# A change to a kernel

A Trainium2 kernel in raw Bass. Each change is traced through the code before it is run; then its result is given, and at the end why.

## The inputs

The reference program's inputs, by name, type and shape:

~~~text
L0_attn_a_hidden_states: float32 [8, 1024, 256]
L0_attn_a_mu_x: float32 [256]
L0_attn_a_W_x1: float32 [160, 256]
L0_attn_a_W_x2: float32 [256, 160]
L0_attn_a_x_bias: float32 [5, 256]
L0_attn_a_W_r: float32 [128, 256]
L0_attn_a_W_k: float32 [128, 256]
L0_attn_a_W_v: float32 [256, 256]
L0_attn_a_W_g: float32 [256, 256]
L0_attn_a_A_w: float32 [64, 256]
L0_attn_a_B_w: float32 [128, 64]
L0_attn_a_b_w: float32 [128]
L0_attn_a_bonus: float32 [4, 32]
L0_attn_a_gn_weight: float32 [256]
L0_attn_a_gn_bias: float32 [256]
L0_attn_a_W_o: float32 [256, 256]
L0_attn_b_Wqkv: float32 [256, 768]
L0_attn_b_bqkv: float32 [768]
L0_attn_b_Wout: float32 [256, 256]
L0_attn_b_bout: float32 [256]
L0_ffn_fast_b: float32 [16, 16]
L0_ffn_w_fc: float32 [1024, 256]
L0_ffn_w_proj: float32 [256, 1024]
L0_ffn_u: float32 [1024, 16]
L0_ffn_v: float32 [16, 256]
L0_ffn_gate: float32 []
~~~

## The kernel

This version passes the check below. Parts that the changes do not touch are left out, as marked.

~~~python
import math
from contextlib import ExitStack
import numpy as np
from concourse import mybir
F32 = mybir.dt.float32
F32R = mybir.dt.float32r
ALU = mybir.AluOpType
ACT = mybir.ActivationFunctionType
AX = mybir.AxisListType
P = 128
BATCH, SEQ, DIM = 8, 1024, 256
KT = DIM // P
TOKENS = BATCH * SEQ
TILES = TOKENS // P
BANK = 512
CHUNK = BANK
CT = CHUNK // P
CHUNKS = TOKENS // CHUNK
EPS = 1e-5
HEADS_A, KD, VD, LOWRANK, GATERANK, MIXES = 4, 128, 256, 32, 64, 5
HK, HV = KD // HEADS_A, VD // HEADS_A
SUB = 32
DIAG = 6
TREE = 7
HIDDEN, RANK = 1024, 16
HT = HIDDEN // P
HEADS, HD, GROUP = 16, 16, 4
GROUPS = HEADS // GROUP
QB = SEQ // P
HALVES = SEQ // BANK
MAIN = 3 * HD
BIASROWS = 4 * QB
SHIFTROW = 96
STACK = SHIFTROW + 2
def round12(a):
    m, e = np.frexp(np.asarray(a, np.float64))
    return np.ldexp(np.rint(m * 4096) / 4096, e).astype(np.float32)
def hi_lo(a):
    hi = round12(a)
    return hi, round12(a - hi)
def slopes():
    start = 2 ** (-2 ** (-(math.log2(HEADS) - 3)))
    return np.asarray([start ** i for i in range(HEADS)], dtype=np.float32)
SLOPE_LO = [h for h in range(HEADS) if hi_lo(slopes()[h])[1] != 0]
# ... lines 45 to 58 left out
    kbias, diag = [], []
# ... lines 60 to 68 left out
    def __init__(self, sem):
        self.sem, self.items, self.count, self.reached = sem, [], 0, {}
    def do(self, issue):
        self.items.append([issue, None, 0])
    def wait(self, *tokens):
        for sem, value in tokens:
            if self.reached.get(sem.name, 0) < value:
                self.reached[sem.name] = value
                self.items.append([None, sem, value])
    def mark(self):
        last = self.items[-1]
        if last[1] is None:
            self.count += 1
            last[1], last[2] = self.sem, 1
            self.marked = (self.sem, self.count)
        return self.marked
    def emit(self, engine):
        for issue, sem, value in self.items:
# ... lines 87 to 94 left out
    def __init__(self, sem):
        self.sem, self.count = sem, 0
    def start(self, queue, out, in_):
        self.count += 16
        queue.items.append([lambda e: e.dma_start(out, in_), self.sem, 16])
        return (self.sem, self.count)
class Slot:
    def __init__(self, buf):
        self.buf, self.read = buf, ()
class Ring:
    def __init__(self, bufs):
        self.slots, self.n = [Slot(b) for b in bufs], 0
    def take(self):
        self.n += 1
        return self.slots[(self.n - 1) % len(self.slots)]
def matmul(pe, out, lhsT, rhs, start=True, stop=True, tile=None):
    if tile is None:
        pe.do(lambda e: e.matmul(out, lhsT, rhs, start=start, stop=stop))
    else:
        pe.do(lambda e: e.matmul(out, lhsT, rhs, start=start, stop=stop, tile_position=tile))
def transpose(pe, out, in_, ident):
    pe.do(lambda e: e.transpose(out, in_, ident))
def activation(act, out, in_, func, bias=0.0, scale=1.0):
    act.do(lambda e: e.activation(out, in_, func, bias=bias, scale=scale))
def copy(q, out, in_):
    q.do(lambda e: e.tensor_copy(out, in_))
def act_copy(act, out, in_):
    act.do(lambda e: e.activation(out, in_, ACT.Copy))
def tensor2(q, out, a, b, op):
    q.do(lambda e: e.tensor_tensor(out, a, b, op))
def scalar2(q, out, in_, s1, s2, op0, op1):
    q.do(lambda e: e.tensor_scalar(out, in_, s1, s2, op0, op1))
def scalar1(q, out, in_, s1, op0):
    q.do(lambda e: e.tensor_scalar(out, in_, s1, None, op0))
def fused(dve, out, in0, scalar, in1, op0, op1):
    dve.do(lambda e: e.scalar_tensor_tensor(out=out, in0=in0, scalar=scalar, in1=in1, op0=op0, op1=op1))
def reduce(dve, out, in_, op, negate=False, absolute=False):
    dve.do(lambda e: e.tensor_reduce(out, in_, axis=AX.X, op=op, negate=negate, apply_absolute_value=absolute))
def memset(q, out, value):
    q.do(lambda e: e.memset(out, value))
def spread(ap, n):
    return ap.unsqueeze(len(ap.shape)).to_broadcast(list(ap.shape) + [n])
def words(ap):
    return ap.bitcast(F32)
def together(*steps):
    steps = [s for s in steps if s is not None]
    while steps:
        for s in list(steps):
            if next(s, steps) is steps:
                steps.remove(s)
class Core:
    def __init__(self, nc, ctx):
        self.nc = nc
        sem = lambda n: ctx.enter_context(nc.semaphore(n))
        self.pe, self.act, self.dve = Queue(sem("pe_done")), Queue(sem("act_done")), Queue(sem("dve_done"))
        self.pool, self.sp = Queue(sem("pool_done")), Queue(sem("sp_done"))
        self.banks = ctx.enter_context(nc.psum_tensor("banks", [P, 8, BANK], F32))
    def run(self):
        with self.nc.Block() as block:
            block.sync(self.sp.emit)
            block.tensor(self.pe.emit)
            block.scalar(self.act.emit)
            block.vector(self.dve.emit)
            block.gpsimd(self.pool.emit)
class Normalizer:
    def __init__(self, core, sb, name, tiles):
        self.core, self.tiles = core, tiles
        self.stats = sb(f"{name}_stats", [P, tiles, 6])
        self.mean_var = sb(f"{name}_mean_var", [P, tiles, 2])
        self.rstd = sb(f"{name}_rstd", [P, tiles])
        self.minus_half = sb(f"{name}_minus_half", [P, tiles])
        memset(core.pool, self.minus_half[:, :], -0.5)
        self.ready = core.pool.mark()
        self.applied = ()
    def statistics(self, x, first, arrived):
        dve, pool = self.core.dve, self.core.pool
        dve.wait(*arrived, *self.applied)
        for i in range(self.tiles):
            dve.do(lambda e, i=i: e.bn_stats(self.stats[:, i, :], x[:, first + i, :]))
        dve.wait(dve.mark())
        for i in range(self.tiles):
            dve.do(lambda e, i=i: e.bn_aggr(self.mean_var[:, i, :], self.stats[:, i, :]))
        pool.wait(self.ready, dve.mark())
        scalar1(pool, self.rstd[:, :], self.mean_var[:, :, 1], EPS, ALU.add)
        pool.wait(pool.mark())
        tensor2(pool, self.rstd[:, :], self.rstd[:, :], self.minus_half[:, :], ALU.pow)
        return pool.mark()
    def scale(self, out, x, first, i):
        scalar2(self.core.dve, out, x[:, first + i, :], self.mean_var[:, i, 0:1], self.rstd[:, i:i + 1],
                ALU.subtract, ALU.mult)
def recurrent_mixer(core, x, x_dram, d):
    nc, pe, act, dve, pool, sp, banks = core.nc, core.pe, core.act, core.dve, core.pool, core.sp, core.banks
    with ExitStack() as ctx:
        sb = lambda n, s, dt=F32: ctx.enter_context(nc.sbuf_tensor("a_" + n, s, dt))
        lane = lambda n: Lane(ctx.enter_context(nc.semaphore("a_" + n)))
        C2 = 2 * SUB
        ident, mask = sb("ident", [P, P]), sb("mask", [P, DIAG * SUB])
        mu_x, x_bias = sb("mu_x", [P, KT]), sb("x_bias", [P, MIXES, KT])
        w_x1 = sb("w_x1", [P, KT, 2 * P])
        w_x2 = sb("w_x2", [P, MIXES, DIM])
        w_r, w_k = sb("w_r", [P, KT, KD]), sb("w_k", [P, KT, KD])
        w_v, w_g, w_o = sb("w_v", [P, KT, VD]), sb("w_g", [P, KT, VD]), sb("w_o", [P, KT, DIM])
        w_a, w_b = sb("w_a", [P, KT, GATERANK]), sb("w_b", [GATERANK, KD])
        b_w, bonus = sb("b_w", [P, 1]), sb("bonus", [P, 1])
        gn_w, gn_b = sb("gn_w", [P, VD]), sb("gn_b", [P, VD])
        xn = Ring([sb(f"xn{i}", [P, DIM]) for i in range(4)])
        xn_t = [sb(f"xn_t{i}", [P, KT, 1 + CHUNK]) for i in range(2)]
        delta = sb("delta", [P, KT, CHUNK])
        z = sb("z", [P, 2, CHUNK])
# ... lines 204 to 211 left out
        k_bonus = sb("k_bonus", [P, CHUNK])
        v = [sb(f"v{i}", [P, CT, VD]) for i in range(2)]
        g_tanh = sb("g_tanh", [P, CT, VD])
        gate = [sb(f"gate{i}", [P, CT, VD]) for i in range(2)]
        masked = sb("masked", [P, HEADS_A, DIAG * SUB])
        diag = sb("diag", [P, HEADS_A, SUB])
        pair = Ring([sb(f"pair{i}", [P, HEADS_A, P]) for i in range(2)])
        k_tok = Ring([sb(f"k_tok{i}", [P, P]) for i in range(2)])
        state = [sb(f"state{i}", [P, VD]) for i in range(2)]
        o = sb("o", [P, CT, VD])
        o_sq = sb("o_sq", [P, CT, VD])
        o_t = sb("o_t", [P, KT, CHUNK])
        sums, rstd, half = sb("sums", [P, CT * HEADS_A]), sb("rstd", [P, CT * HEADS_A]), sb("half", [P, CT * HEADS_A])
        weights, x_lanes = lane("weights"), [lane(f"x{c}") for c in range(CHUNKS)]
        for w in (w_x1, w_x2):
            memset(pool, w[:], 0.0)
        sp.wait(pool.mark())
        tiled = lambda ap: ap.rearrange("(k p) n -> p k n", p=P)
        column = lambda ap: ap.rearrange("(p a) -> p a", a=1)
        x_view = x_dram.rearrange("b (t p) c -> p (b t) c", p=P)
        x_here = []
        def load_x(c):
            x_here.append(x_lanes[c].start(sp, x[:, c * CT:(c + 1) * CT, :], x_view[:, c * CT:(c + 1) * CT, :]))
        load_x(0)
        weights.start(sp, ident[:, :], d["c_ident"])
        weights.start(sp, mu_x[:, :], d["mu_x"])
# ... lines 238 to 247 left out
        weights.start(sp, mask[:, :], d["c_mask"])
        weights.start(sp, gn_w[:, :], d["gn_weight"].partition_broadcast(P))
        loaded = weights.start(sp, gn_b[:, :], d["gn_bias"].partition_broadcast(P))
        for c in range(1, CHUNKS):
            load_x(c)
        for s in pair.slots:
            memset(pool, s.buf[:], 0.0)
        for s in state:
# ... lines 256 to 258 left out
        norm = Normalizer(core, sb, "norm", CT)
        for e in (pe, act, dve, pool):
            e.wait(loaded, zeroed)
        bank = lambda i: banks[:, i, :]
        front, back = Ring([bank(0), bank(1)]), Ring([bank(2), bank(3)])
        products = Slot(banks[:, 4:8, :])
        done = {}
        got = lambda what, c: done.get((what, c), ())
        def prepare(c):
            par, first = c % 2, c * CT
            xt, q0, k0, dec = xn_t[par], q[par], k[par], decay[par]
            rstd_done = norm.statistics(x, first, [x_here[c]])
            dve.wait(rstd_done)
            slots = []
            for i in range(CT):
                s = xn.take()
                dve.wait(*s.read)
                norm.scale(s.buf[:, :], x, first, i)
                slots.append((s, dve.mark()))
            norm.applied = (dve.mark(),)
            yield
# ... lines 280 to 329 left out
            def project(w, s, mixed, rows=P):
                b = front.take()
                pe.wait(mixed, *b.read)
                for kt in range(KT):
                    matmul(pe, b.buf[0:rows, :], w[:, kt, :], s.buf[:, kt, :], kt == 0, kt == KT - 1)
                s.read = (pe.mark(),)
                return b, pe.mark()
# ... lines 337 to 362 left out
            for n, w in ((3, w_v), (4, w_g)):
                s, mixed = mix_in(n)
                yield
                for half_chunk in range(CT // 2):
# ... lines 367 to 380 left out
                    else:
                        act.wait(pe.mark(), *got("gated", c - 1))
                        activation(act, g_tanh[:, two, :], bank2, ACT.Tanh, scale=0.5)
                        dve.wait(act.mark(), *got("out", c - 2))
                        fused(dve, gate[par][:, two, :], g_tanh[:, two, :], 1.0, bank2, ALU.add, ALU.mult)
                        b.read = (dve.mark(),)
                if n == 3:
                    done["v", c] = (act.mark(),)
                    yield
            done["mus", c] = (pe.mark(),)
            done["gated", c] = (dve.mark(),)
            done["mixed", c] = (pool.mark(), dve.mark())
        def recur(c):
            par, first = c % 2, c * CT
            qs, ks = [q[par]] + q_up[1:], [k[par]] + k_up[1:]
            dec = decay[par]
            offset = [0]
# ... lines 398 to 422 left out
                yield
            levelled = [stepped, key, kept, ready[0]]
            pe.wait(*levelled, *got("v", c))
            for i in range(CT):
                tok = i * P
                first_of_sequence = (c * CT + i) % QB == 0
                now, then = (c * CT + i) % 2, (c * CT + i + 1) % 2
                pe.wait(*products.read)
                for part in range(DIAG):
                    kk, qq = (k_bonus, qs[0]) if part == 0 else (ks[part - 1], qs[part - 1])
# ... lines 433 to 450 left out
                b = back.take()
                pe.wait(*b.read)
                transpose(pe, b.buf[:, 0:P], ks[TREE][:, tok:tok + P], ident[:, :])
                kt_slot = k_tok.take()
                act.wait(pe.mark(), *kt_slot.read)
                act_copy(act, kt_slot.buf[:, :], b.buf[:, 0:P])
                k_turned = act.mark()
                b.read = (k_turned,)
                s = pair.take()
                dve.wait(multiplied, *got("summed", 0))
                tensor2(dve, masked[:, :, :], products.buf[:, :, 0:off],
                        mask[:, :].unsqueeze(1).to_broadcast([P, HEADS_A, off]), ALU.mult)
                dve.wait(dve.mark(), *got("placed", 0))
                reduce(dve, diag[:, :, :], masked[:, :, :].rearrange("p h (l t) -> p h t l", l=DIAG), ALU.add)
                summed = dve.mark()
                done["summed", 0] = (summed,)
                act.wait(multiplied, summed, *s.read)
                act_copy(act, s.buf[0:SUB, :, SUB:C2], products.buf[0:SUB, :, off:off + SUB])
                act_copy(act, s.buf[C2:C2 + SUB, :, C2 + SUB:P], products.buf[C2:C2 + SUB, :, off:off + SUB])
                act_copy(act, s.buf[0:C2, :, C2:P], products.buf[0:C2, :, off + SUB:off + SUB + C2])
                products.read = (summed, act.mark())
                for j in range(P // SUB):
                    act_copy(act, s.buf[j * SUB:(j + 1) * SUB, :, j * SUB:(j + 1) * SUB],
                             diag[j * SUB:(j + 1) * SUB, :, :])
                placed = act.mark()
                done["placed", 0] = (placed,)
                yield
                b = back.take()
                pe.wait(*b.read, *got("state", 0))
                if not first_of_sequence:
                    matmul(pe, b.buf[:, 0:VD], qs[TREE][:, tok:tok + P], state[now][:, :], True, False)
                pe.wait(placed)
                for h in range(HEADS_A):
                    matmul(pe, b.buf[:, h * HV:(h + 1) * HV], s.buf[:, h, :], v[par][:, i, h * HV:(h + 1) * HV],
                           first_of_sequence, first_of_sequence or h == HEADS_A - 1)
                s.read = (pe.mark(),)
                act.wait(pe.mark(), *got("o_read", c - 1))
                act_copy(act, o[:, i, :], b.buf[:, 0:VD])
                o_read_out = act.mark()
                b.read = (o_read_out,)
                b = back.take()
                pe.wait(k_turned, *b.read)
                for h in range(HEADS_A):
                    r = h * HK
                    matmul(pe, b.buf[r:r + HK, 0:HV], kt_slot.buf[:, r:r + HK], v[par][:, i, h * HV:(h + 1) * HV],
                           tile=(0, r))
                kt_slot.read = (pe.mark(),)
                dve.wait(pe.mark())
                for h in range(HEADS_A):
                    r, cols = h * HK, slice(h * HV, (h + 1) * HV)
                    if first_of_sequence:
                        copy(dve, state[then][r:r + HK, cols], b.buf[r:r + HK, 0:HV])
                    else:
                        fused(dve, state[then][r:r + HK, cols], state[now][r:r + HK, cols],
                              totals[TREE][r:r + HK, i:i + 1], b.buf[r:r + HK, 0:HV], ALU.mult, ALU.add)
                b.read = (dve.mark(),)
                done["state", 0] = (dve.mark(),)
                dve.wait(dve.mark())
                yield
            done["recurred", c] = (pe.mark(), dve.mark(), act.mark())
            groups = lambda ap: ap.rearrange("p t (h n) -> p (t h) n", n=HV)
            dve.wait(o_read_out)
            reduce(dve, sums[:, :], groups(o[:, :, :]), ALU.add)
            dve.wait(dve.mark())
            scalar1(dve, sums[:, :], sums[:, :], 1.0 / HV, ALU.mult)
# ... lines 516 to 534 left out
            pool.wait(pool.mark())
            tensor2(pool, o[:, :, :], o[:, :, :], wide(gn_b[:, :]), ALU.add)
            dve.wait(pool.mark())
            fused(dve, o[:, :, :], o[:, :, :], 0.5, gate[par][:, :, :], ALU.mult, ALU.mult)
            out_ready = dve.mark()
            yield
            pe.wait(out_ready)
# ... lines 542 to 551 left out
            for i in range(CT):
                b = back.take()
                pe.wait(turned, *b.read)
                for kt in range(KT):
                    matmul(pe, b.buf[:, 0:DIM], o_t[:, kt, i * P:(i + 1) * P], w_o[:, kt, :], kt == 0, kt == KT - 1)
                dve.wait(pe.mark())
                tensor2(dve, x[:, first + i, :], x[:, first + i, :], b.buf[:, 0:DIM], ALU.add)
                b.read = (dve.mark(),)
                if i % 2:
                    yield
            done["projected", c] = (pe.mark(),)
            done["out", c] = (dve.mark(),)
        together(prepare(0))
        for c in range(CHUNKS):
            together(prepare(c + 1) if c + 1 < CHUNKS else None, recur(c))
        core.run()
def feed_forward(core, x, d, tag, out_dram=None):
    nc, pe, act, dve, pool, sp, banks = core.nc, core.pe, core.act, core.dve, core.pool, core.sp, core.banks
    with ExitStack() as ctx:
        sb = lambda n, s, dt=F32: ctx.enter_context(nc.sbuf_tensor(f"{tag}_{n}", s, dt))
        lane = lambda n: Lane(ctx.enter_context(nc.semaphore(f"{tag}_{n}")))
        COPIES = 3
        ROWS = COPIES * SUB
# ... lines 575 to 578 left out
        gate = sb("gate", [P, 1])
# ... lines 580 to 587 left out
        u3_t = sb("u3_t", [ROWS, HIDDEN], F32R)
        low_in = sb("low_in", [P, KT, ROWS])
        low_hi, low_lo = sb("low_hi", [P, KT, ROWS], F32R), sb("low_lo", [P, KT, ROWS], F32R)
        xn = Ring([sb(f"xn{i}", [P, DIM]) for i in range(4)])
        x_hi = Ring([sb(f"x_hi{i}", [P, KT, CHUNK], F32R) for i in range(1)])
        x_lo = sb("x_lo", [P, KT, CHUNK], F32R)
        low = sb("low", [ROWS, CHUNK], F32R)
        relu = Ring([sb(f"relu{i}", [P, CHUNK]) for i in range(2)])
        square = Ring([sb(f"square{i}", [P, CHUNK]) for i in range(2)])
# ... lines 597 to 600 left out
        front, back = Ring([bank(i) for i in range(5)]), Ring([bank(i) for i in range(5, 8)])
        norm = Normalizer(core, sb, "norm", CT)
        weights = lane("weights")
# ... lines 604 to 680 left out
        dve.wait(act.mark())
        done = {}
        got = lambda what, c: done.get((what, c), ())
        stored = [lane(f"out{i}") for i in range(2)] if out_dram is not None else []
        out_view = out_dram.rearrange("b (t p) c -> p (b t) c", p=P) if out_dram is not None else None
        def up(c):
            par, first = c % 2, c * CT
            rstd_done = norm.statistics(x, first, ())
            dve.wait(rstd_done)
            slots = []
            for i in range(CT):
                s = xn.take()
                dve.wait(*s.read)
                norm.scale(s.buf[:, :], x, first, i)
                slots.append((s, dve.mark()))
            norm.applied = (dve.mark(),)
            yield
# ... lines 698 to 743 left out
            xh.read = (pe.mark(),)
            done["up", c] = (dve.mark(),)
        def down(c):
            par, first = c % 2, c * CT
            pe.wait(*got("up", c))
            for i in range(CT):
                b = back.take()
                pe.wait(*b.read)
                for m in range(HT):
                    for r in (r_hi, r_lo):
                        matmul(pe, b.buf[:, 0:DIM], r[par][:, m, i * P:(i + 1) * P], proj_t[:, m, :],
                               m == 0 and r is r_hi, m == HT - 1 and r is r_lo)
                    if m == HT // 2:
                        yield
                s = scaled_out.take()
                dve.wait(pe.mark(), *s.read)
                tensor2(dve, s.buf[:, :], b.buf[:, 0:DIM], scale_row[:, :], ALU.mult)
                b.read = (dve.mark(),)
                pool.wait(dve.mark())
                tensor2(pool, x[:, first + i, :], x[:, first + i, :], s.buf[:, :], ALU.add)
                s.read = (pool.mark(),)
                yield
            done["down", c] = (pe.mark(),)
            if out_dram is not None:
                sp.wait(pool.mark())
                stored[c % 2].start(sp, out_view[:, first:first + CT, :], x[:, first:first + CT, :])
        together(up(0))
        for c in range(CHUNKS):
            together(up(c + 1) if c + 1 < CHUNKS else None, down(c))
        for s in stored:
            sp.wait((s.sem, s.count))
        core.run()
def attention(core, x, d):
    nc, pe, act, dve, pool, sp, banks = core.nc, core.pe, core.act, core.dve, core.pool, core.sp, core.banks
    with ExitStack() as ctx:
        sb = lambda n, s, dt=F32: ctx.enter_context(nc.sbuf_tensor("b_" + n, s, dt))
        lane = lambda n: Lane(ctx.enter_context(nc.semaphore("b_" + n)))
        GW = GROUP * HD
        VW = HD + 1
        SLOT = P // GROUP
# ... lines 784 to 788 left out
        b_v, b_out = sb("b_v", [P, DIM]), sb("b_out", [P, DIM])
        q_stack = sb("q_stack", [STACK, 2 * GROUP, SEQ], F32R)
        k_stack = sb("k_stack", [STACK, 2 * GROUP, SEQ], F32R)
        xn = Ring([sb(f"xn{i}", [P, DIM]) for i in range(2)])
        xn_t = sb("xn_t", [P, KT, SEQ])
        qk = Ring([sb("qk", [P, BANK])])
        qk_hi, qk_lo = sb("qk_hi", [P, SEQ], F32R), sb("qk_lo", [P, SEQ], F32R)
# ... lines 796 to 804 left out
        shift_dram = [nc.dram_tensor(f"b_shift_dram{i}", (2, GROUP, SEQ), F32R, kind="Internal").ap() for i in range(2)]
# ... lines 806 to 808 left out
        norm = Normalizer(core, sb, "norm", QB)
        weights, tables_lane = lane("weights"), lane("tables")
# ... lines 811 to 818 left out
        k_bias = nc.dram_tensor("b_k_bias", (HEADS, BIASROWS, SEQ), F32R, kind="Internal").ap()
# ... lines 820 to 844 left out
        done = {}
        got = lambda what, g: done.get((what, g), ())
        stack_lane = [lane(f"stack{i}") for i in range(2)]
        shift_out, shift_in = lane("shift_out"), lane("shift_in")
        def table(h):
            at = h + sum(other < h for other in SLOPE_LO)
            return [tables[:, at + i, :] for i in range(1 + (h in SLOPE_LO))]
        def add_block_bias(out, h):
            parts = table(h)
            for n, t in enumerate(parts):
                matmul(pe, out, ident_r[:, :], t, False, n == len(parts) - 1)
        def front(g):
            b, hg, slot0 = g // GROUPS, g % GROUPS, g % 2 * GROUP
            if hg == 0:
                rstd_done = norm.statistics(x, b * QB, ())
                dve.wait(rstd_done)
                for i in range(0, QB, 2):
                    m = misc.take()
                    pe.wait(*m.read)
                    for j in range(2):
                        s = xn.take()
                        dve.wait(*s.read)
                        norm.scale(s.buf[:, :], x, b * QB, i + j)
                        pe.wait(dve.mark())
                        for kt in range(KT):
                            at = (kt * 2 + j) * P
# ... lines 871 to 942 left out
            out = shift_out.start(sp, words(shift_dram[g % 2].rearrange("a h (b n) -> (a h b) n", n=P)), words(shift[:, :]))
            done["shift_out", g] = (out,)
            sp.wait(out)
            done["shift_in", g] = (shift_in.start(sp, words(q_stack[SHIFTROW:STACK, slot0:slot0 + GROUP, :]), words(shift_dram[g % 2])),)
        def back(g):
            b, hg, slot0 = g // GROUPS, g % GROUPS, g % 2 * GROUP
            if hg == 0:
# ... lines 950 to 1020 left out
            if hg == GROUPS - 1:
                pe.wait(dve.mark())
                for i in range(QB):
# ... lines 1024 to 1033 left out
                    for kt in range(KT):
                        matmul(pe, m.buf[:, 0:DIM], att_t[:, kt, :], w_out[:, kt, :], kt == 0, kt == KT - 1)
                    done["att_t_read", 0] = (pe.mark(),)
                    tile = x[:, b * QB + i, :]
                    dve.wait(pe.mark())
                    tensor2(dve, tile, tile, m.buf[:, 0:DIM], ALU.add)
                    m.read = (dve.mark(),)
                    pool.wait(dve.mark())
                    tensor2(pool, tile, tile, b_out[:, :], ALU.add)
                    yield
        n = BATCH * GROUPS
        together(front(0))
        for g in range(n):
            if g % GROUPS == 0:
                done["xn_read", g // GROUPS] = ()
            together(front(g + 1) if g + 1 < n else None, back(g))
            done["xn_read", g // GROUPS] = got("projected", g // GROUPS) + got("v_made", g // GROUPS)
        core.run()
def build(nc, d, out):
    with ExitStack() as ctx:
        core = Core(nc, ctx)
        x = ctx.enter_context(nc.sbuf_tensor("x", [P, TILES, DIM], F32))
        recurrent_mixer(core, x, d["hidden_states"], d)
        feed_forward(core, x, d, "ffn1")
        attention(core, x, d)
        feed_forward(core, x, d, "ffn2", out)
BY_PARTITION = ("mu_x", "x_bias")
TRANSPOSED = ("W_x1", "W_x2", "W_r", "W_k", "W_v", "W_g", "A_w", "B_w", "W_o", "fast_b")
def lay_out(name, a):
    a = np.asarray(a)
    if name in TRANSPOSED:
        a = a.T
    if name in BY_PARTITION:
        a = np.moveaxis(a.reshape(a.shape[:-1] + (-1, P)), -1, 0)
    return np.ascontiguousarray(a.reshape(1, 1) if a.ndim == 0 else a)
def kernel(**inputs):
# ... lines 1070 to 1073 left out
    for name, a in list(inputs.items()) + list(constants().items()):
# ... lines 1075 to 1077 left out
        d[short] = nc.dram_tensor(short, a.shape, mybir.dt.from_np(a.dtype), kind="ExternalInput").ap()
    out = nc.dram_tensor("out", (BATCH, SEQ, DIM), F32, kind="ExternalOutput").ap()
# ... lines 1080 to 1082 left out
~~~

## The check

Each version is built for the chip and then run in the instruction-level simulator with its race detector on. The run must end, and the outputs must be finite and agree with the reference within bounds. A version can fail by a data race, a semaphore race, a deadlock, NaN or inf, wrong values, a read of memory that it has not written, or a refusal by the build. The simulator fills memory that was never written with NaN and refuses most reads of bytes that still belong to an earlier tile.

## Change 1, to the kernel above

~~~diff
--- before.py
+++ after.py
@@ -134,14 +134,21 @@
     q.do(lambda e: e.memset(out, value))
 def spread(ap, n):
     return ap.unsqueeze(len(ap.shape)).to_broadcast(list(ap.shape) + [n])
+def token_tiles(dram):
+    return dram.rearrange("b (t p) c -> p (b t) c", p=P)
 def words(ap):
     return ap.bitcast(F32)
-def together(*steps):
-    steps = [s for s in steps if s is not None]
-    while steps:
-        for s in list(steps):
-            if next(s, steps) is steps:
-                steps.remove(s)
+class Pipeline:
+    def __init__(self):
+        self.steps = {}
+    def together(self, *stages):
+        running = [[name, gen, 0] for name, gen in (s for s in stages if s is not None)]
+        while running:
+            stage = min(running, key=lambda r: (r[2] + 0.5) / self.steps.get(r[0], 8))
+            if next(stage[1], running) is running:
+                self.steps[stage[0]] = max(stage[2], 1)
+                running.remove(stage)
+            stage[2] += 1
 class Core:
     def __init__(self, nc, ctx):
         self.nc = nc
@@ -166,11 +173,11 @@
         memset(core.pool, self.minus_half[:, :], -0.5)
         self.ready = core.pool.mark()
         self.applied = ()
-    def statistics(self, x, first, arrived):
+    def statistics(self, x, arrived):
         dve, pool = self.core.dve, self.core.pool
         dve.wait(*arrived, *self.applied)
         for i in range(self.tiles):
-            dve.do(lambda e, i=i: e.bn_stats(self.stats[:, i, :], x[:, first + i, :]))
+            dve.do(lambda e, i=i: e.bn_stats(self.stats[:, i, :], x[:, i, :]))
         dve.wait(dve.mark())
         for i in range(self.tiles):
             dve.do(lambda e, i=i: e.bn_aggr(self.mean_var[:, i, :], self.stats[:, i, :]))
@@ -179,15 +186,16 @@
         pool.wait(pool.mark())
         tensor2(pool, self.rstd[:, :], self.rstd[:, :], self.minus_half[:, :], ALU.pow)
         return pool.mark()
-    def scale(self, out, x, first, i):
-        scalar2(self.core.dve, out, x[:, first + i, :], self.mean_var[:, i, 0:1], self.rstd[:, i:i + 1],
+    def scale(self, out, x, i):
+        scalar2(self.core.dve, out, x[:, i, :], self.mean_var[:, i, 0:1], self.rstd[:, i:i + 1],
                 ALU.subtract, ALU.mult)
-def recurrent_mixer(core, x, x_dram, d):
+def recurrent_mixer(core, x_in, x_out, d):
     nc, pe, act, dve, pool, sp, banks = core.nc, core.pe, core.act, core.dve, core.pool, core.sp, core.banks
     with ExitStack() as ctx:
         sb = lambda n, s, dt=F32: ctx.enter_context(nc.sbuf_tensor("a_" + n, s, dt))
         lane = lambda n: Lane(ctx.enter_context(nc.semaphore("a_" + n)))
         C2 = 2 * SUB
+        X_BUFS = 5
         ident, mask = sb("ident", [P, P]), sb("mask", [P, DIAG * SUB])
         mu_x, x_bias = sb("mu_x", [P, KT]), sb("x_bias", [P, MIXES, KT])
         w_x1 = sb("w_x1", [P, KT, 2 * P])
@@ -197,6 +205,7 @@
         w_a, w_b = sb("w_a", [P, KT, GATERANK]), sb("w_b", [GATERANK, KD])
         b_w, bonus = sb("b_w", [P, 1]), sb("bonus", [P, 1])
         gn_w, gn_b = sb("gn_w", [P, VD]), sb("gn_b", [P, VD])
+        xs = [sb(f"x{i}", [P, CT, DIM]) for i in range(X_BUFS)]
         xn = Ring([sb(f"xn{i}", [P, DIM]) for i in range(4)])
         xn_t = [sb(f"xn_t{i}", [P, KT, 1 + CHUNK]) for i in range(2)]
         delta = sb("delta", [P, KT, CHUNK])
@@ -212,26 +221,30 @@
         k_bonus = sb("k_bonus", [P, CHUNK])
         v = [sb(f"v{i}", [P, CT, VD]) for i in range(2)]
         g_tanh = sb("g_tanh", [P, CT, VD])
-        gate = [sb(f"gate{i}", [P, CT, VD]) for i in range(2)]
+        gate = [sb(f"gate{i}", [P, CT, VD]) for i in range(3)]
         masked = sb("masked", [P, HEADS_A, DIAG * SUB])
         diag = sb("diag", [P, HEADS_A, SUB])
         pair = Ring([sb(f"pair{i}", [P, HEADS_A, P]) for i in range(2)])
         k_tok = Ring([sb(f"k_tok{i}", [P, P]) for i in range(2)])
         state = [sb(f"state{i}", [P, VD]) for i in range(2)]
-        o = sb("o", [P, CT, VD])
+        o_bufs = [sb(f"o{i}", [P, CT, VD]) for i in range(2)]
         o_sq = sb("o_sq", [P, CT, VD])
         o_t = sb("o_t", [P, KT, CHUNK])
         sums, rstd, half = sb("sums", [P, CT * HEADS_A]), sb("rstd", [P, CT * HEADS_A]), sb("half", [P, CT * HEADS_A])
-        weights, x_lanes = lane("weights"), [lane(f"x{c}") for c in range(CHUNKS)]
+        weights = lane("weights")
+        loads, stores = [lane(f"load{i}") for i in range(X_BUFS)], [lane(f"store{i}") for i in range(X_BUFS)]
         for w in (w_x1, w_x2):
             memset(pool, w[:], 0.0)
         sp.wait(pool.mark())
         tiled = lambda ap: ap.rearrange("(k p) n -> p k n", p=P)
         column = lambda ap: ap.rearrange("(p a) -> p a", a=1)
-        x_view = x_dram.rearrange("b (t p) c -> p (b t) c", p=P)
-        x_here = []
+        done = {}
+        got = lambda what, c: done.get((what, c), ())
         def load_x(c):
-            x_here.append(x_lanes[c].start(sp, x[:, c * CT:(c + 1) * CT, :], x_view[:, c * CT:(c + 1) * CT, :]))
+            if c < CHUNKS:
+                sp.wait(*got("stored", c - X_BUFS))
+                done["x", c] = (loads[c % X_BUFS].start(sp, xs[c % X_BUFS][:, :, :],
+                                                        token_tiles(x_in)[:, c * CT:(c + 1) * CT, :]),)
         load_x(0)
         weights.start(sp, ident[:, :], d["c_ident"])
         weights.start(sp, mu_x[:, :], d["mu_x"])
@@ -248,8 +261,7 @@
         weights.start(sp, mask[:, :], d["c_mask"])
         weights.start(sp, gn_w[:, :], d["gn_weight"].partition_broadcast(P))
         loaded = weights.start(sp, gn_b[:, :], d["gn_bias"].partition_broadcast(P))
-        for c in range(1, CHUNKS):
-            load_x(c)
+        load_x(1)
         for s in pair.slots:
             memset(pool, s.buf[:], 0.0)
         for s in state:
@@ -262,18 +274,17 @@
         bank = lambda i: banks[:, i, :]
         front, back = Ring([bank(0), bank(1)]), Ring([bank(2), bank(3)])
         products = Slot(banks[:, 4:8, :])
-        done = {}
-        got = lambda what, c: done.get((what, c), ())
         def prepare(c):
-            par, first = c % 2, c * CT
+            par, x = c % 2, xs[c % X_BUFS]
             xt, q0, k0, dec = xn_t[par], q[par], k[par], decay[par]
-            rstd_done = norm.statistics(x, first, [x_here[c]])
+            load_x(c + 2)
+            rstd_done = norm.statistics(x, got("x", c))
             dve.wait(rstd_done)
             slots = []
             for i in range(CT):
                 s = xn.take()
                 dve.wait(*s.read)
-                norm.scale(s.buf[:, :], x, first, i)
+                norm.scale(s.buf[:, :], x, i)
                 slots.append((s, dve.mark()))
             norm.applied = (dve.mark(),)
             yield
@@ -381,8 +392,8 @@
                     else:
                         act.wait(pe.mark(), *got("gated", c - 1))
                         activation(act, g_tanh[:, two, :], bank2, ACT.Tanh, scale=0.5)
-                        dve.wait(act.mark(), *got("out", c - 2))
-                        fused(dve, gate[par][:, two, :], g_tanh[:, two, :], 1.0, bank2, ALU.add, ALU.mult)
+                        dve.wait(act.mark(), *got("gate_read", c - 3))
+                        fused(dve, gate[c % 3][:, two, :], g_tanh[:, two, :], 1.0, bank2, ALU.add, ALU.mult)
                         b.read = (dve.mark(),)
                 if n == 3:
                     done["v", c] = (act.mark(),)
@@ -391,7 +402,7 @@
             done["gated", c] = (dve.mark(),)
             done["mixed", c] = (pool.mark(), dve.mark())
         def recur(c):
-            par, first = c % 2, c * CT
+            par, o = c % 2, o_bufs[c % 2]
             qs, ks = [q[par]] + q_up[1:], [k[par]] + k_up[1:]
             dec = decay[par]
             offset = [0]
@@ -423,10 +434,8 @@
                 yield
             levelled = [stepped, key, kept, ready[0]]
             pe.wait(*levelled, *got("v", c))
-            for i in range(CT):
+            def pair_products(i):
                 tok = i * P
-                first_of_sequence = (c * CT + i) % QB == 0
-                now, then = (c * CT + i) % 2, (c * CT + i + 1) % 2
                 pe.wait(*products.read)
                 for part in range(DIAG):
                     kk, qq = (k_bonus, qs[0]) if part == 0 else (ks[part - 1], qs[part - 1])
@@ -451,65 +460,77 @@
                 b = back.take()
                 pe.wait(*b.read)
                 transpose(pe, b.buf[:, 0:P], ks[TREE][:, tok:tok + P], ident[:, :])
-                kt_slot = k_tok.take()
-                act.wait(pe.mark(), *kt_slot.read)
-                act_copy(act, kt_slot.buf[:, :], b.buf[:, 0:P])
-                k_turned = act.mark()
-                b.read = (k_turned,)
-                s = pair.take()
+                turned, keys, s = pe.mark(), k_tok.take(), pair.take()
                 dve.wait(multiplied, *got("summed", 0))
                 tensor2(dve, masked[:, :, :], products.buf[:, :, 0:off],
                         mask[:, :].unsqueeze(1).to_broadcast([P, HEADS_A, off]), ALU.mult)
-                dve.wait(dve.mark(), *got("placed", 0))
-                reduce(dve, diag[:, :, :], masked[:, :, :].rearrange("p h (l t) -> p h t l", l=DIAG), ALU.add)
-                summed = dve.mark()
-                done["summed", 0] = (summed,)
-                act.wait(multiplied, summed, *s.read)
+                act.wait(multiplied, dve.mark(), *s.read)
                 act_copy(act, s.buf[0:SUB, :, SUB:C2], products.buf[0:SUB, :, off:off + SUB])
                 act_copy(act, s.buf[C2:C2 + SUB, :, C2 + SUB:P], products.buf[C2:C2 + SUB, :, off:off + SUB])
                 act_copy(act, s.buf[0:C2, :, C2:P], products.buf[0:C2, :, off + SUB:off + SUB + C2])
-                products.read = (summed, act.mark())
+                products.read = (dve.mark(), act.mark())
+                act.wait(turned, *keys.read)
+                act_copy(act, keys.buf[:, :], b.buf[:, 0:P])
+                b.read = (act.mark(),)
+                k_turned = act.mark()
+                dve.wait(dve.mark(), *got("placed", 0))
+                reduce(dve, diag[:, :, :], masked[:, :, :].rearrange("p h (l t) -> p h t l", l=DIAG), ALU.add)
+                done["summed", 0] = (dve.mark(),)
+                act.wait(dve.mark())
                 for j in range(P // SUB):
                     act_copy(act, s.buf[j * SUB:(j + 1) * SUB, :, j * SUB:(j + 1) * SUB],
                              diag[j * SUB:(j + 1) * SUB, :, :])
-                placed = act.mark()
-                done["placed", 0] = (placed,)
-                yield
+                done["placed", 0] = (act.mark(),)
+                return keys, k_turned, s, act.mark()
+            def advance(i, keys, k_turned, s, placed):
+                tok = i * P
+                first_of_sequence = (c * CT + i) % QB == 0
+                now, then = (c * CT + i) % 2, (c * CT + i + 1) % 2
+                b = back.take()
+                pe.wait(k_turned, *b.read)
+                for h in range(HEADS_A):
+                    r = h * HK
+                    matmul(pe, b.buf[r:r + HK, 0:HV], keys.buf[:, r:r + HK], v[par][:, i, h * HV:(h + 1) * HV],
+                           tile=(0, r))
+                keys.read = (pe.mark(),)
+                kv_done, kv = pe.mark(), b
                 b = back.take()
                 pe.wait(*b.read, *got("state", 0))
                 if not first_of_sequence:
                     matmul(pe, b.buf[:, 0:VD], qs[TREE][:, tok:tok + P], state[now][:, :], True, False)
+                dve.wait(kv_done, *got("state_read", 0), *got("state", 0))
+                for h in range(HEADS_A):
+                    r, cols = h * HK, slice(h * HV, (h + 1) * HV)
+                    if first_of_sequence:
+                        copy(dve, state[then][r:r + HK, cols], kv.buf[r:r + HK, 0:HV])
+                    else:
+                        fused(dve, state[then][r:r + HK, cols], state[now][r:r + HK, cols],
+                              totals[TREE][r:r + HK, i:i + 1], kv.buf[r:r + HK, 0:HV], ALU.mult, ALU.add)
+                kv.read = (dve.mark(),)
+                done["state", 0] = (dve.mark(),)
                 pe.wait(placed)
                 for h in range(HEADS_A):
                     matmul(pe, b.buf[:, h * HV:(h + 1) * HV], s.buf[:, h, :], v[par][:, i, h * HV:(h + 1) * HV],
                            first_of_sequence, first_of_sequence or h == HEADS_A - 1)
-                s.read = (pe.mark(),)
-                act.wait(pe.mark(), *got("o_read", c - 1))
+                s.read = done["state_read", 0] = (pe.mark(),)
+                act.wait(pe.mark(), *got("o_read", c - 2))
                 act_copy(act, o[:, i, :], b.buf[:, 0:VD])
-                o_read_out = act.mark()
-                b.read = (o_read_out,)
-                b = back.take()
-                pe.wait(k_turned, *b.read)
-                for h in range(HEADS_A):
-                    r = h * HK
-                    matmul(pe, b.buf[r:r + HK, 0:HV], kt_slot.buf[:, r:r + HK], v[par][:, i, h * HV:(h + 1) * HV],
-                           tile=(0, r))
-                kt_slot.read = (pe.mark(),)
-                dve.wait(pe.mark())
-                for h in range(HEADS_A):
-                    r, cols = h * HK, slice(h * HV, (h + 1) * HV)
-                    if first_of_sequence:
-                        copy(dve, state[then][r:r + HK, cols], b.buf[r:r + HK, 0:HV])
-                    else:
-                        fused(dve, state[then][r:r + HK, cols], state[now][r:r + HK, cols],
-                              totals[TREE][r:r + HK, i:i + 1], b.buf[r:r + HK, 0:HV], ALU.mult, ALU.add)
-                b.read = (dve.mark(),)
-                done["state", 0] = (dve.mark(),)
-                dve.wait(dve.mark())
+                b.read = (act.mark(),)
+            ahead = pair_products(0)
+            yield
+            for i in range(CT):
+                current = ahead
+                if i + 1 < CT:
+                    ahead = pair_products(i + 1)
+                    yield
+                advance(i, *current)
                 yield
+            done["o", c] = (act.mark(),)
             done["recurred", c] = (pe.mark(), dve.mark(), act.mark())
+        def finish(c):
+            o, x = o_bufs[c % 2], xs[c % X_BUFS]
             groups = lambda ap: ap.rearrange("p t (h n) -> p (t h) n", n=HV)
-            dve.wait(o_read_out)
+            dve.wait(*got("o", c), *got("rstd_read", c - 1))
             reduce(dve, sums[:, :], groups(o[:, :, :]), ALU.add)
             dve.wait(dve.mark())
             scalar1(dve, sums[:, :], sums[:, :], 1.0 / HV, ALU.mult)
@@ -535,7 +556,8 @@
             pool.wait(pool.mark())
             tensor2(pool, o[:, :, :], o[:, :, :], wide(gn_b[:, :]), ALU.add)
             dve.wait(pool.mark())
-            fused(dve, o[:, :, :], o[:, :, :], 0.5, gate[par][:, :, :], ALU.mult, ALU.mult)
+            fused(dve, o[:, :, :], o[:, :, :], 0.5, gate[c % 3][:, :, :], ALU.mult, ALU.mult)
+            done["gate_read", c] = (dve.mark(),)
             out_ready = dve.mark()
             yield
             pe.wait(out_ready)
@@ -555,17 +577,22 @@
                 for kt in range(KT):
                     matmul(pe, b.buf[:, 0:DIM], o_t[:, kt, i * P:(i + 1) * P], w_o[:, kt, :], kt == 0, kt == KT - 1)
                 dve.wait(pe.mark())
-                tensor2(dve, x[:, first + i, :], x[:, first + i, :], b.buf[:, 0:DIM], ALU.add)
+                tensor2(dve, x[:, i, :], x[:, i, :], b.buf[:, 0:DIM], ALU.add)
                 b.read = (dve.mark(),)
                 if i % 2:
                     yield
             done["projected", c] = (pe.mark(),)
-            done["out", c] = (dve.mark(),)
-        together(prepare(0))
-        for c in range(CHUNKS):
-            together(prepare(c + 1) if c + 1 < CHUNKS else None, recur(c))
+            sp.wait(dve.mark())
+            done["stored", c] = (stores[c % X_BUFS].start(sp, token_tiles(x_out)[:, c * CT:(c + 1) * CT, :], x[:, :, :]),)
+        pipeline = Pipeline()
+        for c in range(-1, CHUNKS + 1):
+            pipeline.together(("recur", recur(c)) if 0 <= c < CHUNKS else None,
+                              ("finish", finish(c - 1)) if c > 0 else None,
+                              ("prepare", prepare(c + 1)) if c + 1 < CHUNKS else None)
+        for s in stores:
+            sp.wait((s.sem, s.count))
         core.run()
-def feed_forward(core, x, d, tag, out_dram=None):
+def feed_forward(core, x_in, x_out, d, tag):
     nc, pe, act, dve, pool, sp, banks = core.nc, core.pe, core.act, core.dve, core.pool, core.sp, core.banks
     with ExitStack() as ctx:
         sb = lambda n, s, dt=F32: ctx.enter_context(nc.sbuf_tensor(f"{tag}_{n}", s, dt))
@@ -588,9 +615,11 @@
         u3_t = sb("u3_t", [ROWS, HIDDEN], F32R)
         low_in = sb("low_in", [P, KT, ROWS])
         low_hi, low_lo = sb("low_hi", [P, KT, ROWS], F32R), sb("low_lo", [P, KT, ROWS], F32R)
+        X_BUFS = 4
+        xs = [sb(f"x{i}", [P, CT, DIM]) for i in range(X_BUFS)]
         xn = Ring([sb(f"xn{i}", [P, DIM]) for i in range(4)])
-        x_hi = Ring([sb(f"x_hi{i}", [P, KT, CHUNK], F32R) for i in range(1)])
-        x_lo = sb("x_lo", [P, KT, CHUNK], F32R)
+        x_hi = Ring([sb(f"x_hi{i}", [P, KT, CHUNK], F32R) for i in range(2)])
+        x_lo_bufs = [sb(f"x_lo{i}", [P, KT, CHUNK], F32R) for i in range(2)]
         low = sb("low", [ROWS, CHUNK], F32R)
         relu = Ring([sb(f"relu{i}", [P, CHUNK]) for i in range(2)])
         square = Ring([sb(f"square{i}", [P, CHUNK]) for i in range(2)])
@@ -681,17 +710,22 @@
         dve.wait(act.mark())
         done = {}
         got = lambda what, c: done.get((what, c), ())
-        stored = [lane(f"out{i}") for i in range(2)] if out_dram is not None else []
-        out_view = out_dram.rearrange("b (t p) c -> p (b t) c", p=P) if out_dram is not None else None
+        loads, stores = [lane(f"load{i}") for i in range(X_BUFS)], [lane(f"store{i}") for i in range(X_BUFS)]
+        def load_x(c):
+            if c < CHUNKS:
+                sp.wait(*got("stored", c - X_BUFS))
+                done["x", c] = (loads[c % X_BUFS].start(sp, xs[c % X_BUFS][:, :, :],
+                                                        token_tiles(x_in)[:, c * CT:(c + 1) * CT, :]),)
         def up(c):
-            par, first = c % 2, c * CT
-            rstd_done = norm.statistics(x, first, ())
+            par, x, x_lo = c % 2, xs[c % X_BUFS], x_lo_bufs[c % 2]
+            load_x(c + 2)
+            rstd_done = norm.statistics(x, got("x", c))
             dve.wait(rstd_done)
             slots = []
             for i in range(CT):
                 s = xn.take()
                 dve.wait(*s.read)
-                norm.scale(s.buf[:, :], x, first, i)
+                norm.scale(s.buf[:, :], x, i)
                 slots.append((s, dve.mark()))
             norm.applied = (dve.mark(),)
             yield
@@ -744,7 +778,7 @@
             xh.read = (pe.mark(),)
             done["up", c] = (dve.mark(),)
         def down(c):
-            par, first = c % 2, c * CT
+            par, x = c % 2, xs[c % X_BUFS]
             pe.wait(*got("up", c))
             for i in range(CT):
                 b = back.take()
@@ -760,20 +794,21 @@
                 tensor2(dve, s.buf[:, :], b.buf[:, 0:DIM], scale_row[:, :], ALU.mult)
                 b.read = (dve.mark(),)
                 pool.wait(dve.mark())
-                tensor2(pool, x[:, first + i, :], x[:, first + i, :], s.buf[:, :], ALU.add)
+                tensor2(pool, x[:, i, :], x[:, i, :], s.buf[:, :], ALU.add)
                 s.read = (pool.mark(),)
                 yield
             done["down", c] = (pe.mark(),)
-            if out_dram is not None:
-                sp.wait(pool.mark())
-                stored[c % 2].start(sp, out_view[:, first:first + CT, :], x[:, first:first + CT, :])
-        together(up(0))
-        for c in range(CHUNKS):
-            together(up(c + 1) if c + 1 < CHUNKS else None, down(c))
-        for s in stored:
+            sp.wait(pool.mark())
+            done["stored", c] = (stores[c % X_BUFS].start(sp, token_tiles(x_out)[:, c * CT:(c + 1) * CT, :], x[:, :, :]),)
+        load_x(0)
+        load_x(1)
+        pipeline = Pipeline()
+        for c in range(-1, CHUNKS):
+            pipeline.together(("down", down(c)) if c >= 0 else None, ("up", up(c + 1)) if c + 1 < CHUNKS else None)
+        for s in stores:
             sp.wait((s.sem, s.count))
         core.run()
-def attention(core, x, d):
+def attention(core, x_in, x_out, d):
     nc, pe, act, dve, pool, sp, banks = core.nc, core.pe, core.act, core.dve, core.pool, core.sp, core.banks
     with ExitStack() as ctx:
         sb = lambda n, s, dt=F32: ctx.enter_context(nc.sbuf_tensor("b_" + n, s, dt))
@@ -789,6 +824,8 @@
         b_v, b_out = sb("b_v", [P, DIM]), sb("b_out", [P, DIM])
         q_stack = sb("q_stack", [STACK, 2 * GROUP, SEQ], F32R)
         k_stack = sb("k_stack", [STACK, 2 * GROUP, SEQ], F32R)
+        X_BUFS = 3
+        xs = [sb(f"x{i}", [P, QB, DIM]) for i in range(X_BUFS)]
         xn = Ring([sb(f"xn{i}", [P, DIM]) for i in range(2)])
         xn_t = sb("xn_t", [P, KT, SEQ])
         qk = Ring([sb("qk", [P, BANK])])
@@ -846,6 +883,12 @@
         got = lambda what, g: done.get((what, g), ())
         stack_lane = [lane(f"stack{i}") for i in range(2)]
         shift_out, shift_in = lane("shift_out"), lane("shift_in")
+        loads, stores = [lane(f"load{i}") for i in range(X_BUFS)], [lane(f"store{i}") for i in range(X_BUFS)]
+        def load_x(b):
+            if b < BATCH:
+                sp.wait(*got("stored", b - X_BUFS))
+                done["x", b] = (loads[b % X_BUFS].start(sp, xs[b % X_BUFS][:, :, :],
+                                                        token_tiles(x_in)[:, b * QB:(b + 1) * QB, :]),)
         def table(h):
             at = h + sum(other < h for other in SLOPE_LO)
             return [tables[:, at + i, :] for i in range(1 + (h in SLOPE_LO))]
@@ -856,7 +899,9 @@
         def front(g):
             b, hg, slot0 = g // GROUPS, g % GROUPS, g % 2 * GROUP
             if hg == 0:
-                rstd_done = norm.statistics(x, b * QB, ())
+                x = xs[b % X_BUFS]
+                load_x(b + 1)
+                rstd_done = norm.statistics(x, got("x", b))
                 dve.wait(rstd_done)
                 for i in range(0, QB, 2):
                     m = misc.take()
@@ -864,7 +909,7 @@
                     for j in range(2):
                         s = xn.take()
                         dve.wait(*s.read)
-                        norm.scale(s.buf[:, :], x, b * QB, i + j)
+                        norm.scale(s.buf[:, :], x, i + j)
                         pe.wait(dve.mark())
                         for kt in range(KT):
                             at = (kt * 2 + j) * P
@@ -1034,29 +1079,34 @@
                     for kt in range(KT):
                         matmul(pe, m.buf[:, 0:DIM], att_t[:, kt, :], w_out[:, kt, :], kt == 0, kt == KT - 1)
                     done["att_t_read", 0] = (pe.mark(),)
-                    tile = x[:, b * QB + i, :]
+                    tile = xs[b % X_BUFS][:, i, :]
                     dve.wait(pe.mark())
                     tensor2(dve, tile, tile, m.buf[:, 0:DIM], ALU.add)
                     m.read = (dve.mark(),)
                     pool.wait(dve.mark())
                     tensor2(pool, tile, tile, b_out[:, :], ALU.add)
                     yield
+                sp.wait(pool.mark())
+                done["stored", b] = (stores[b % X_BUFS].start(sp, token_tiles(x_out)[:, b * QB:(b + 1) * QB, :],
+                                                              xs[b % X_BUFS][:, :, :]),)
+        load_x(0)
         n = BATCH * GROUPS
-        together(front(0))
-        for g in range(n):
-            if g % GROUPS == 0:
-                done["xn_read", g // GROUPS] = ()
-            together(front(g + 1) if g + 1 < n else None, back(g))
-            done["xn_read", g // GROUPS] = got("projected", g // GROUPS) + got("v_made", g // GROUPS)
+        pipeline = Pipeline()
+        for g in range(-1, n):
+            pipeline.together(("back", back(g)) if g >= 0 else None, ("front", front(g + 1)) if g + 1 < n else None)
+            b = g // GROUPS
+            done["xn_read", b] = got("projected", b) + got("v_made", b)
+        for s in stores:
+            sp.wait((s.sem, s.count))
         core.run()
 def build(nc, d, out):
     with ExitStack() as ctx:
         core = Core(nc, ctx)
-        x = ctx.enter_context(nc.sbuf_tensor("x", [P, TILES, DIM], F32))
-        recurrent_mixer(core, x, d["hidden_states"], d)
-        feed_forward(core, x, d, "ffn1")
-        attention(core, x, d)
-        feed_forward(core, x, d, "ffn2", out)
+        between = [nc.dram_tensor(f"x{i}", (BATCH, SEQ, DIM), F32, kind="Internal").ap() for i in range(3)]
+        recurrent_mixer(core, d["hidden_states"], between[0], d)
+        feed_forward(core, between[0], between[1], d, "ffn1")
+        attention(core, between[1], between[2], d)
+        feed_forward(core, between[2], out, d, "ffn2")
 BY_PARTITION = ("mu_x", "x_bias")
 TRANSPOSED = ("W_x1", "W_x2", "W_r", "W_k", "W_v", "W_g", "A_w", "B_w", "W_o", "fast_b")
 def lay_out(name, a):
~~~

### Trace

1. The diff in order.
 - `token_tiles` added; `together` becomes `Pipeline.together`, which picks the stage with the least relative progress.
 - `Normalizer` drops `first`.
 - Mixer: `xs` (5 slots), 5 load and 5 store lanes, `gate` 3 deep, `o_bufs` 2 deep.
 - `recur` splits into `pair_products`, `advance` and a separate `finish`.
 - Feed-forward: 4 x slots, two `x_hi` slots, two `x_lo` buffers, load/store lanes.
 - Attention: 3 batch slots, lanes, a new `xn_read` placement.
 - `build`: the 64 KiB resident `x` becomes three Internal DRAM tensors.

2. Space. The resident `x` was 64·256·4 = 64 KiB per partition. The mixer adds 20 + 4 (`gate`) + 4 (`o`) KiB, the feed-forward 16 + 4 + 4, attention 24. All shrink.

3. Can the new scheduler make a cycle? A token exists only after `mark()` or `start()` has run, so every wait names an item traced earlier. The trace order is itself a legal order, so no cycle forms. The real risk is `got` read before its `done`, which returns `()` and drops a wait. A second risk is `mark()` when the last item is a wait: it returns `self.marked`, possibly older than an unmarked instruction. Both are tested below.

4. Loop ends. Mixer c = -1 runs only `prepare(0)`; c = 0 runs `recur(0)` and `prepare(1)`; c = 1 adds `finish(0)`; c = 15 runs `recur(15)`, `finish(14)`; c = 16 runs `finish(15)`. Feed-forward ends with `down(15)`, attention with `back(31)`. Nothing is skipped or doubled.

5. Mixer x slots. `prepare(c)` calls `load_x(c + 2)`, which waits `got("stored", c - 3)`. `prepare(7)` runs in iteration 6 and loads chunk 9 into slot 4, last held by chunk 4. `finish(4)` ran in iteration 5, so its token exists. The store waited on the DVE adds. Chunks 0 and 1 load at setup, chunk 2 in `prepare(0)`. `statistics` waits `got("x", c)`, always set two prepares earlier or at setup.

6. Can two DMAs share a lane in flight? Load 9 on `loads[4]` starts only after SP waited store 4, which follows DVE's wait on load 4. Store 9 on `stores[4]` follows load 9. Each lane has one DMA outstanding, which is what the Trainium skill (DMA page) asks of a semaphore counted in 16s.

7. Feed-forward x: `up(c)` loads c + 2 into slot (c - 2) % 4 and waits `stored(c - 2)`, set in iteration c - 2, before iteration c - 1 runs `up(c)`. Attention: `front(4b)` runs in iteration 4b - 1 and waits `stored(b - 2)`, set in iteration 4b - 5. Live batches b - 1, b, b + 1 take distinct slots.

8. `pair_products(i + 1)` runs before `advance(i)`. Are `pair` and `k_tok` taken too soon? Calls run pp0, pp1, adv0, pp2, adv1, pp3, adv2, adv3. pp2 takes slot 0, whose `read` adv0 set; pp3 takes slot 1 after adv1. The next chunk's pp0 follows adv3. Closed.

9. `products`, banks 4 to 7. DVE multiplies into `masked`; `act.wait(multiplied, dve.mark(), *s.read)` puts the ACT reads after it; `products.read = (dve.mark(), act.mark())` names that tensor2 and the last of three copies, and the next `pe.wait(*products.read)` holds PE. The reduce was taken out of that token, but it reads `masked` only. `masked` is guarded by `got("summed", 0)`, `diag` by `got("placed", 0)`, and ACT waits the reduce before reading `diag`. No PSUM overlap.

10. `back`, banks 2 and 3, shared by `recur` and `finish`. In `pair_products`, `advance` and the printed projection loop, each `read` is set before the following yield. `advance` holds both: `kv` and `b` take opposite banks, each with its own `pe.wait(*b.read)`. DVE reads `kv` while PE accumulates in `b`, different banks. The lines between `pe.wait(out_ready)` and that loop are unseen.

11. `state`. Step n writes `state[(n+1) % 2]`, which PE read in step n - 1. `dve.wait(kv_done, *got("state_read", 0), *got("state", 0))` covers that PE read and the DVE read-after-write; the removed `dve.wait(dve.mark())` is thereby replaced. PE waits `got("state", 0)` before reading `state[now]`. At n = 0 and n = 8 the matmul is skipped and a copy restarts the state. The accumulation in `b` opens with a start over 256 columns and later heads add; on first-of-sequence tiles each head is its own group on disjoint columns.

12. `o` and `gate`. `recur(c)` writes `o_bufs[c % 2]` after `got("o_read", c - 2)`; `finish(c - 2)` ran in iteration c - 1, though the line that sets the key is unseen. `gate[c % 3]` waits `gate_read(c - 3)`, set in iteration c - 2, before `prepare(c)` in iteration c - 1.

13. `rstd_read` appears without a printed setter. If empty, are `sums` and `rstd` exposed? `finish(c - 1)` has `dve.wait(pool.mark())` after Pool's last step, so DVE in `finish(c)` is already past Pool's reads and past the DVE reads that Pool had waited for. Closed either way.

14. Marks after yields: `done["o", c]`, `sp.wait(dve.mark())` and `sp.wait(pool.mark())` come after other stages may have queued work. In the mixer and the feed-forward each producer was already marked (`b.read`, `s.read`), so the returned count is at least that one.

15. Feed-forward `low` stays single while `x_hi` doubles. Its writer must follow the PE product of its own chunk, which is queued behind the previous chunk's `xh.read` mark; the Trainium skill (TensorE page) states that matmuls complete in program order. `x_lo` follows `x_hi`'s parity. The writing lines are unseen.

16. Attention `xn_read`: after iteration 4b + 2, `projected(b)` from `front(4b + 3)` is set, before `front(4b + 4)` in the next iteration. The first trip sets key -1 to `()`. Readers in `front` are unseen.

17. DRAM between phases: each phase ends with SP waiting every store's full count, and the next phase's loads issue from SP.

18. Weighing: no printed line yields a lost wait. The riskiest new access is the early `state[then]` write, closed by `got("state_read", 0)`. What remains is unseen lines in `finish`, `front` and `back` under a new interleaving. The forecast is a pass.

Verdict before the run: it passes the check (chance of passing: 80 in 100).

### Result

The version failed with a semaphore race.

~~~text
SemaphoreRace: SP (I-19253) increments semaphore 130:b_shift_in from 16 to 32 and is not ordered after PE (I-20787)'s wait for it >= 16, which can be met by SP (I-19219) (incremented it to 16) and also by this update: on hardware the wait may pass after either.
~~~

## Trying a fix

`b_shift_in` is one lane for every g. SP (I-19219) is `front(0)`'s `shift_in.start`, reaching 16; SP (I-19253) is `front(1)`'s, reaching 32. PE (I-20787) waits for 16, most likely in left-out lines of `back(0)`. Nothing orders the 32 after that wait, so 16 could be filled by parts of both DMAs. The old `together` gave each stage one step in turn; `Pipeline.together` picks by relative step counts, so `front(1)` can queue the PE work behind its shift before `back(0)` queues its wait. Step 6 checks only load and store lanes. The repair needs one lane per slot parity, as `stack_lane` and `shift_dram` have. An extra SP wait for `back(g)` would tie the stages together again. `shift_out` is waited by SP itself before its next start and needs no change.

~~~diff
--- before.py
+++ after.py
@@ -883,5 +883,5 @@
         got = lambda what, g: done.get((what, g), ())
         stack_lane = [lane(f"stack{i}") for i in range(2)]
-        shift_out, shift_in = lane("shift_out"), lane("shift_in")
+        shift_out, shift_in = lane("shift_out"), [lane(f"shift_in{i}") for i in range(2)]
         loads, stores = [lane(f"load{i}") for i in range(X_BUFS)], [lane(f"store{i}") for i in range(X_BUFS)]
         def load_x(b):
@@ -989,5 +989,5 @@
             done["shift_out", g] = (out,)
             sp.wait(out)
-            done["shift_in", g] = (shift_in.start(sp, words(q_stack[SHIFTROW:STACK, slot0:slot0 + GROUP, :]), words(shift_dram[g % 2])),)
+            done["shift_in", g] = (shift_in[g % 2].start(sp, words(q_stack[SHIFTROW:STACK, slot0:slot0 + GROUP, :]), words(shift_dram[g % 2])),)
         def back(g):
             b, hg, slot0 = g // GROUPS, g % GROUPS, g % 2 * GROUP
~~~

The DMAs of g and g + 1 now count on different semaphores. The next user of a lane is `front(g + 2)`, traced after all of `back(g)`; its shift very likely depends on PE products queued behind that wait, which orders the increment. One semaphore is added and no SBUF. The token carries its own semaphore, so left-out readers need no change unless they name `shift_in`. A second race in unseen attention lines under the new interleaving is the main risk. Chance of passing: 82 in 100.

The patched version passed the check.

The run confirms that two lanes clear this race and that no second one shows; the patched version was not run on a chip. The patch cures the fault for one more semaphore and gives up no overlap. Both edits were run together. Where PE's wait stands, and that the shift of `front(g + 2)` depends on PE work behind it, were guesses at left-out lines. No other printed lane needs the same change.

## Why change 1 failed

The message reports that the increment to 32 is not ordered after PE's wait for 16 and could help to meet it. The rule behind it: an increment that a wait does not count must be ordered after that wait, or after the increments that the wait counted. The Trainium skill (DMA page) gives the hardware form, two DMAs in flight sharing one semaphore. Before the change, the order of the engine queues likely protected the lane, which was already shared.

Whether a chip is harmed is unclear: SP waits for `shift_out` of g + 1 first. If that DMA uses 16 engines, the page's strongly ordered increments put the two-partition write of `shift_in` g before it. The declaration of `shift` is left out, but the DRAM view has 2·4·8 = 64 rows, which 16 divides.

The trace in hindsight. No step visited `shift_out, shift_in = lane("shift_out"), lane("shift_in")`. Step 6 asked the right question, whether two DMAs can share a lane, but only of the new load and store lanes. Step 3 examined the scheduler for cycles and dropped waits, not for an increment that overtakes a wait, so its "The real risk is `got` read before its `done`" was wrong. Step 18 named only unseen lines as the remaining risk, although the faulty lane is printed, and its forecast of a pass was wrong.

Three printed facts pointed there: `front(g + 1)` runs beside `back(g)`; `stack_lane` has two lanes while `shift_in` has one; and `sp.wait(out)` makes SP wait for `shift_out` but not for the previous `shift_in`. The patched version gives `shift_in` the same two lanes.

The slot and loop counts in steps 4, 5 and 7 hold.

To carry over. When a change alters how pipeline stages interleave, recheck every existing DMA semaphore shared by neighbouring iterations, not only the new ones: the next increment must be ordered after the consumer's wait or after the increments that the wait counted, or each in-flight slot needs its own semaphore.
